# A change to a kernel

A Trainium2 kernel in raw Bass. Each change is traced through the code before it is run; then its result is given, and at the end why.

## The inputs

From the reference program:

~~~python
kernel_name = 'mk_conv_attn_hybrid_d2_conv_nchw512_r2_44bffa'
~~~

The reference program's inputs, by name, type and shape:

~~~text
x: float32 [4, 256, 32, 32]
L0_conv_wq: float32 [32, 256]
L0_conv_wk: float32 [32, 256]
L0_conv_wv: float32 [256, 256]
L0_conv_gamma: float32 [1]
L1_attn_gn_scale: float32 [256]
L1_attn_gn_bias: float32 [256]
L1_attn_w_qkv: float32 [256, 768]
L1_attn_b_qkv: float32 [768]
L1_attn_w_proj: float32 [256, 256]
L1_attn_b_proj: float32 [256]
L1_ffn_Wr: float32 [256, 8]
L1_ffn_br: float32 [8]
L1_ffn_W1: float32 [8, 256, 1024]
L1_ffn_b1: float32 [8, 1024]
L1_ffn_W2: float32 [8, 1024, 256]
L1_ffn_b2: float32 [8, 256]
~~~

## The kernel

This version passes the check below. Parts that the changes do not touch are left out, as marked.

~~~python
from contextlib import ExitStack
import numpy as np
import concourse.bass as bass
from concourse import mybir
F32 = mybir.dt.float32
F32R = mybir.dt.float32r
I32 = mybir.dt.int32
ALU = mybir.AluOpType
ACT = mybir.ActivationFunctionType
AX = mybir.AxisListType
P = 128
B, C, N = 4, 256, 1024
CT = C // P
NB = N // P
HALF = 512
D = 32
NH = C // D
HG = P // D
GROUPS = 32
E, H = 8, 1024
KC = H // P
# ... lines 22 to 27 stand in the diff
SCALE = float(1.0 / np.sqrt(D))
RSQRT_SEED = float(0x5F3759DF)
class Steps:
    def __init__(self, eng, sem, base=0):
        self.eng, self.sem, self.base, self.n = eng, sem, base, 0
    def did(self, ins):
        self.n += 1
        ins.then_inc(self.sem, 1)
    def wait(self):
        self.eng.wait_ge(self.sem, self.base + self.n)
def raw(ap):
    return ap.bitcast(F32)
def flat(bank_pair):
    return bank_pair.rearrange("p a n -> p (a n)")
# ... lines 42 to 46 left out
    for _ in range(3):
# ... lines 48 to 53 left out
class Phase:
    def __init__(self, nc, ctx, tag):
        self.nc, self.ctx, self.tag = nc, ctx, tag
    def sb(self, name, shape, dt=F32):
        return self.ctx.enter_context(self.nc.sbuf_tensor(self.tag + name, shape, dt))
    def ps(self, name, shape):
        return self.ctx.enter_context(self.nc.psum_tensor(self.tag + name, shape, F32))
    def sems(self, *names):
        got = [self.ctx.enter_context(self.nc.semaphore(self.tag + n)) for n in names]
# ... lines 63 to 65 left out
def layer_norm(nc, st, done, lnt, res, mv, var, rstd, tmp):
# ... lines 67 to 70 left out
        last = nc.vector.tensor_scalar(lnt[:, j, :], res[:, j, :], mv[:, j, 0:1], rstd[:, j:j + 1],
                                       ALU.subtract, ALU.mult)
    last.then_inc(done, 1)
# ... lines 74 to 78 left out
def turn(nc, dst, blocks, ident):
    for j in range(NB):
        last = nc.tensor.transpose(dst[:, j // 4, j % 4 * P:(j % 4 + 1) * P], blocks(j), ident[:, :])
    return last
def by_token(nc, dst, src, w, q):
    for j in range(4):
        for t in range(CT):
            last = nc.tensor.matmul(dst[:, j // 2, j % 2 * C:(j % 2 + 1) * C],
                                    src[:, t, (4 * q + j) * P:(4 * q + j + 1) * P], w[:, t, :],
# ... lines 88 to 94 stand in the diff
    def __init__(self, nc, ctx, memory):
        self.nc, self.memory, sems = nc, memory, Phase(nc, ctx, "s_")
        self.stk, self.vh = [], []
        self.slots(range(EARLY))
# ... lines 99 to 102 left out
        self.stack_in = [sems.sems(f"stack_in{s}") for s in range(SLOTS)]
        self.maxrow_in = [sems.sems(f"maxrow_in{s}") for s in range(SLOTS)]
        self.pe_max, self.pe_maxt, self.a_mrow = sems.sems("pe_max", "pe_maxt", "a_mrow")
        self.v_max, self.v_mh, self.v_split = sems.sems("v_max", "v_mh", "v_split")
    def sb(self, name, shape, dt=F32):
        return self.memory.enter_context(self.nc.sbuf_tensor("s_" + name, shape, dt, side="right"))
# ... lines 109 to 112 left out
    def loaded(self, sem_of, per, t, j):
        return sem_of[j % SLOTS], (t + j // SLOTS + 1) * per
    def load(self, sp, io, t, j):
# ... lines 116 to 118 left out
        for st, parts in zip(self.stk[s], ((q_hi, q_lo, q_hi), (k_hi, k_hi, k_lo))):
            for r, part in enumerate(parts):
                sp.dma_start(raw(st[r * D:(r + 1) * D, :]), part).then_inc(self.stack_in[s], 16)
        sp.dma_start(self.vh[s][:, :, :],
                     io["v_scr"][:, bass.ds(h, 1)].rearrange("p o (j d) -> p (o j) d", d=D)).then_inc(self.stack_in[s], 16)
    def maxima(self, pe, ps_m, g, s, nb, first=False):
        n_st, m_st = self.stk[s]
        for half in range(2):
            if not first:
                pe.wait_ge(self.v_max, 2 * g + half - 1)
            self.nc.tensor.matmul(ps_m[:, half, :], n_st[0:STACK, nb * P:(nb + 1) * P],
                                  m_st[0:STACK, half * HALF:(half + 1) * HALF], start=True, stop=True).then_inc(self.pe_max, 1)
    def block_max(self, dve, ps_m, g, k, nb):
        for half in range(2):
            dve.wait_ge(self.pe_max, 2 * g + half + 1)
            self.nc.vector.tensor_reduce(self.nmax[k][:, nb, half:half + 1], ps_m[:, half, :], AX.X, ALU.max,
                                         negate=True).then_inc(self.v_max, 1)
    def split_max(self, dve, t, j, first=False):
        h, nm, msplit = SLOTS * t + j, self.nmax[j % 2], self.msplit
        dve.wait_ge(self.v_max, 2 * NB * (h + 1))
        if not first:
            dve.wait_ge(self.pe_maxt, h)
        self.nc.vector.tensor_tensor(self.nmaxes[:, :], nm[:, :, 0], nm[:, :, 1], ALU.min).then_inc(self.v_mh, 1)
        dve.wait_ge(self.v_mh, 2 * h + 1)
        self.nc.vector.tensor_copy(msplit[:, 0:NB], self.nmaxes[:, :]).then_inc(self.v_mh, 1)
        dve.wait_ge(self.v_mh, 2 * h + 2)
        self.nc.vector.tensor_tensor(msplit[:, NB:2 * NB], self.nmaxes[:, :], raw(msplit[:, 0:NB]),
                                     ALU.subtract).then_inc(self.v_split, 1)
    def max_turn(self, pe, dst, ident, t, j):
        pe.wait_ge(self.v_split, SLOTS * t + j + 1)
        self.nc.tensor.transpose(dst[0:2 * NB, 0:P], raw(self.msplit[:, :]), ident[:, :]).then_inc(self.pe_maxt, 1)
    def next_rows(self, act, src, t, j, first=False):
        act.wait_ge(self.pe_maxt, SLOTS * t + j + 1)
        if not first:
            act.wait_ge(*self.loaded(self.maxrow_in, 32, t, j - 1))
        self.nc.scalar.activation(self.mrow[:, :], src[0:2 * NB, 0:P], ACT.Copy).then_inc(self.a_mrow, 1)
    def max_rows(self, sp, t, j):
        sp.wait_ge(self.a_mrow, SLOTS * t + j + 1)
        for part in range(2):
            sp.dma_start(raw(self.stk[j % SLOTS][0][STACK + part:STACK + part + 1, :]),
                         raw(self.mrow[part * NB:(part + 1) * NB, :])).then_inc(self.maxrow_in[j % SLOTS], 16)
def conv_phase(nc, io, keep, hd):
    with ExitStack() as ctx:
        ph = Phase(nc, ctx, "a_")
        sb, ps, sem = ph.sb, ph.ps, ph.sems
        ident, gmat = keep["ident"], sb("gmat", [P, P])
# ... lines 165 to 169 left out
        res, lnt = [sb(f"res{k}", [P, NB, C]) for k in range(2)], sb("lnt", [P, NB, C])
# ... lines 171 to 173 left out
        stk = [[sb(f"stk{k}{x}", [ROWS, N], F32R) for x in "nm"] for k in range(2)]
        expd = sb("expd", [P, NB, N])
# ... lines 176 to 181 left out
        rc, rg = sb("rc", [P, 1]), sb("rg", [P, 1])
# ... lines 183 to 187 left out
        ps_e = [ps(f"ps_e{k}", [P, 2, HALF]) for k in range(2)]
        ps_m = ps("ps_m", [P, 2, HALF])
        ps_v = ps("ps_v", [P, 2, HALF])
        turned_max, sums = ps_v[0:2 * NB, 0, 0:P], ps_m[:, 0, 0:CT]
        qk0_in, v0_in, xc_half_in = sem("qk0_in", "v0_in", "xc_half_in")
        consts_in, xc_in, stack_in, maxrow_in = sem("consts_in", "xc_in", "stack_in", "maxrow_in")
        xt_in = [sem(f"xt_in{k}") for k in range(2)]
        spilled, v_stored = sem("spilled"), hd.v_stored
        r_stored = [sem(f"r_stored{k}") for k in range(2)]
        pe_qk0, pe_v0, pe_max, pe_maxt = sem("pe_qk0", "pe_v0", "pe_max", "pe_maxt")
        pe_exp, pe_pv0, pe_lnt, pe_gn, pe_qk1, pe_v1 = sem("pe_exp", "pe_pv0", "pe_lnt", "pe_gn", "pe_qk1", "pe_v1")
        a_hi0, a_v0, a_mrow, a_exp, a_h, a_hi = sem("a_hi0", "a_v0", "a_mrow", "a_exp", "a_h", "a_hi")
        v_set, v_step, v_mh, v_lo0, v_max, v_split = sem("v_set", "v_step", "v_mh", "v_lo0", "v_max", "v_split")
# ... lines 201 to 207 stand in the diff
            (w_qk1[:, :, :, :], io["w_qk1"].rearrange("(t p) g m -> p t g m", p=P)),
            (w_v1[:, :, :], io["w_v1"].rearrange("(t p) m -> p t m", p=P)),
            (b_qk1[:, :], io["b_qk1"]), (gnw[:, :, :], io["gnw"]),
            (b_v1[:, :], io["b_v1"].partition_broadcast(P)),
# ... lines 212 to 215 left out
        with nc.Block() as block:
            @block.sync
            def _(sp):
                def image_in(b):
                    sp.dma_start(x_c[:, :, :], io["x_c"][b].rearrange("(t p) n -> p t n", p=P)).then_inc(xc_in, 16)
                def stacks(b):
                    sp.wait_ge(v_lo0, b + 1)
                    if b >= 2:
                        sp.wait_ge(pe_exp, NB * (b - 1))
                    n_st, m_st = stk[b % 2]
                    q_hi, q_lo, k_hi, k_lo = hi0[0:D, :], lo0[0:D, :], hi0[D:2 * D, :], lo0[D:2 * D, :]
                    for st, parts in ((n_st, (k_hi, k_lo, k_hi)), (m_st, (q_hi, q_hi, q_lo))):
                        for r, part in enumerate(parts):
                            sp.dma_start(raw(st[r * D:(r + 1) * D, :]), raw(part)).then_inc(stack_in, 16)
                def max_rows(b):
                    sp.wait_ge(a_mrow, b + 1)
                    for part in range(2):
                        sp.dma_start(raw(stk[b % 2][0][STACK + part:STACK + part + 1, :]),
                                     raw(mrow[part * NB:(part + 1) * NB, :])).then_inc(maxrow_in, 16)
# ... lines 235 to 282 left out
            def _(pool):
# ... lines 284 to 301 left out
            def _(act):
                def project(b):
                    act.wait_ge(pe_qk0, b + 1)
                    if b:
                        act.wait_ge(stack_in, 96 * b)
                    nc.scalar.activation(hi0[:, :], flat(ps_m[0:2 * D]), ACT.Copy).then_inc(a_hi0, 1)
# ... lines 308 to 313 left out
                def max_rows(b):
                    act.wait_ge(pe_maxt, b + 1)
                    if b:
                        act.wait_ge(maxrow_in, 32 * b)
                    nc.scalar.activation(mrow[:, :], turned_max, ACT.Copy).then_inc(a_mrow, 1)
# ... lines 319 to 326 left out
                def heads_in(b):
# ... lines 328 to 330 left out
                    for t in range(CT):
                        nc.scalar.activation(h_c[:, t, :], flat(ps_e[t]), ACT.Identity,
                                             scale=gab[:, 0, t:t + 1], bias=gab[:, 1, t:t + 1]).then_inc(a_h, 1)
# ... lines 334 to 355 left out
            def _(pe):
                def project(b):
# ... lines 358 to 384 left out
                def maxima(b, nb):
                    n_st, m_st = stk[b % 2]
                    if nb == 0:
                        pe.wait_ge(stack_in, 96 * b + 96)
                    for half in range(2):
                        if b + nb:
                            pe.wait_ge(v_max, 2 * (b * NB + nb) + half - 1)
                        nc.tensor.matmul(ps_m[:, half, :], n_st[0:STACK, nb * P:(nb + 1) * P],
                                         m_st[0:STACK, half * HALF:(half + 1) * HALF], start=True, stop=True).then_inc(pe_max, 1)
                def max_turn(b):
                    pe.wait_ge(v_split, b + 1)
                    if b == 0:
                        pe.wait_ge(a_v0, PIECES)
                    else:
                        pe.wait_ge(v_res0, NB * b - 1)
                    nc.tensor.transpose(turned_max, raw(msplit[:, :]), ident[:, :]).then_inc(pe_maxt, 1)
                def scores(b, m):
# ... lines 402 to 414 left out
                def outputs(b, j):
# ... lines 416 to 502 left out
            def _(dve):
# ... lines 504 to 510 left out
                def project(b):
                    dve.wait_ge(a_hi0, b + 1)
                    nc.vector.tensor_tensor(lo0[:, :], flat(ps_m[0:2 * D]), raw(hi0[:, :]), ALU.subtract).then_inc(v_lo0, 1)
                def block_max(b, nb):
                    for half in range(2):
                        dve.wait_ge(pe_max, 2 * (b * NB + nb) + half + 1)
                        nc.vector.tensor_reduce(nmax[b % 2][:, nb, half:half + 1], ps_m[:, half, :], AX.X, ALU.max,
                                                negate=True).then_inc(v_max, 1)
                def split_max(b):
                    dve.wait_ge(v_max, 2 * (b * NB + NB))
                    if b:
                        dve.wait_ge(pe_maxt, b)
                    nm = nmax[b % 2]
                    nc.vector.tensor_tensor(nmaxes[:, :], nm[:, :, 0], nm[:, :, 1], ALU.min).then_inc(v_mh, 1)
                    dve.wait_ge(v_mh, 2 * b + 1)
                    nc.vector.tensor_copy(msplit[:, 0:NB], nmaxes[:, :]).then_inc(v_mh, 1)
                    dve.wait_ge(v_mh, 2 * b + 2)
                    nc.vector.tensor_tensor(msplit[:, NB:2 * NB], nmaxes[:, :], raw(msplit[:, 0:NB]), ALU.subtract).then_inc(v_split, 1)
# ... lines 529 to 619 left out
                for i, (part, n) in enumerate(last_image):
                    part(B - 1, n)
                    first = sum(HEAD_BLOCKS[:i])
                    for g in range(first, first + HEAD_BLOCKS[i]):
                        hd.block_max(dve, ps_m, g, g // NB, g % NB)
                        if g == NB - 1:
                            hd.split_max(dve, 0, 0, first=True)
def head_phase(nc, io, keep, sems, hd):
    with ExitStack() as ctx:
# ... lines 629 to 651 stand in the diff
                  (keep["w_pr"][:, :, :], io["w_pr"].rearrange("(t p) m -> p t m", p=P)),
                  (keep["w_rt"][:, :, :], io["w_rt"].rearrange("(t p) m -> p t m", p=P))]
        def stream(eng, head):
            head(0, 0, first=True)
            with eng.Fori(0, HEADS // SLOTS - 1) as t:
                for j in range(1, SLOTS + 1):
                    head(t, j)
            for j in range(1, SLOTS):
                head(HEADS // SLOTS - 1, j, left=SLOTS - 1 - j)
        with nc.Block() as block:
            @block.sync
            def _(sp):
# ... lines 664 to 691 stand in the diff
                for s in range(EARLY, SLOTS):
                    nc.gpsimd.memset(raw(stk[s][1][STACK:ROWS, :]), 1.0).then_inc(g_set, 1)
                    pool.wait_ge(g_set, s - EARLY + 1)
                nc.gpsimd.memset(padding[:, 0:C], 0.0).then_inc(g_zero, 1)
                pool.dma_start(padding[:, C:C + 1].bitcast(I32), io["pad_id"]).then_inc(pad_in, 16)
# ... lines 697 to 805 stand in the diff
def rows_out(pool, io, keep, sems, b):
    done = sems["last_scattered" if b == B - 1 else "scattered"]
    for i in range(b * NB, (b + 1) * NB):
        pool.indirect_dma_start(io["xs_scr"][:, :], bass.IndirectOffsetOnAxis(ap=keep["pos"][:, i:i + 1], axis=0),
                                keep["lnt"][:, i, :], None).then_inc(done, 16)
def output_phase(nc, io, keep, sems):
# ... lines 812 to 825 stand in the diff
        pause = sb("pause", [P, 1])
        var, rstd, tmp = sb("var", [P, NB]), sb("rstd", [P, NB]), sb("tmp", [P, NB])
        ps_v = [ps(f"ps_v{k}", [P, 2, HALF]) for k in range(2)]
        ps_l = [ps(f"ps_l{k}", [P, HALF]) for k in range(2)]
        ps_r = ps("ps_r", [P, HALF])
# ... lines 831 to 839 stand in the diff
            @block.sync
            def _(sp):
                res_load(sp, io, keep, sems, 1)
# ... lines 843 to 848 left out
                sp.dma_start(keep["b1_t"][:, :, :], io["b1_t"]).then_inc(sems["bias_in"], 16)
                for b in range(B):
                    sp.wait_ge(v_res1, 2 * b + 2)
                    sp.dma_start(io["t_scr"][b * N:(b + 1) * N, :].rearrange("(j p) c -> p j c", p=P), res[b % 2][:, :, :]).then_inc(t_stored, 16)
# ... lines 853 to 856 left out
                    elif b == B - 2:
                        sp.wait_ge(t_stored, 16 * b + 16)
                        sp.wait_ge(v_l2, b + 1)
                        sp.dma_start(keep["res0"][:, :, :], io["b2"].partition_broadcast(P)).then_inc(sems["bias_in"], 16)
                sp.wait_ge(t_stored, 16 * B)
            @block.gpsimd
            def _(pool):
                pool.wait_ge(ids_in, 16)
                nc.gpsimd.tensor_copy(lnt[:, :, C].bitcast(I32), token_id[:, :]).then_inc(g_ids, 1)
                pool.wait_ge(g_ids, 1)
                for b in range(B - 1):
                    pool.wait_ge(sems["v_pos"], b + 1)
# ... lines 869 to 887 stand in the diff
                            act.wait_ge(pe_l2t, 2 * n + t + 1)
# ... lines 889 to 908 stand in the diff
                    for t in range(CT):
                        if n:
                            pe.wait_ge(a_l2t, 2 * n + t - 1)
                        for j in range(4):
                            last = nc.tensor.transpose(ps_l[t][:, j * P:(j + 1) * P],
                                                       lnt[:, b * NB + 4 * half + j, t * P:(t + 1) * P], ident[:, :])
                        last.then_inc(pe_l2t, 1)
                def route(b, half):
                    if b and half == 0:
                        pe.wait_ge(v_rt, b)
                    pe.wait_ge(a_l2t, 4 * b + 2 * half + 2)
                    for j in range(4):
                        for t in range(CT):
                            last = nc.tensor.matmul(ps_r[:, (4 * half + j) * E:(4 * half + j + 1) * E],
                                                    l2_c[:, t, j * P:(j + 1) * P], w_rt[:, t, :],
                                                    start=(t == 0), stop=(t == CT - 1))
                    last.then_inc(pe_rt, 1)
                def count(b):
                    oh = onehot[:, :, :].rearrange("p t e -> p (t e)")
                    pe.wait_ge(v_onehot, b + 1)
# ... lines 929 to 938 stand in the diff
                        project(b + 1, 0)
                    turn_norm(b, 0)
                    if b + 1 < B:
                        project(b + 1, 1)
                    if b:
# ... lines 944 to 951 stand in the diff
            def _(dve):
                dve.wait_ge(consts_in, all_consts)
                dve.wait_ge(region_in, 64)
# ... lines 955 to 959 left out
                def residual(b):
                    r = res[b % 2]
                    for q in range(2):
                        dve.wait_ge(pe_pr, 2 * b + q + 1)
                        dve.wait_ge(res_in[b % 2], 16 * (b // 2 + 1))
                        nc.vector.tensor_tensor(r[:, 4 * q:4 * q + 4, :], flat(ps_v[q]).rearrange("p (j c) -> p j c", c=C),
                                                r[:, 4 * q:4 * q + 4, :], ALU.add).then_inc(v_res1, 1)
                        dve.wait_ge(v_res1, 2 * b + q + 1)
# ... lines 968 to 972 left out
                def router(b):
                    dve.wait_ge(pe_rt, 2 * b + 2)
                    nc.vector.tensor_tensor(logits[:, :, :], ps_r[:, 0:NB * E].rearrange("p (j e) -> p j e", e=E),
                                            over_blocks(b_rt[:, :], NB), ALU.add).then_inc(v_rt, 1)
# ... lines 977 to 983 left out
                def positions(b):
# ... lines 985 to 991 left out
                    nc.vector.tensor_copy(pos[:, first:first + NB], pos_f[:, :]).then_inc(sems["v_pos"], 1)
                    dve.wait_ge(sems["v_pos"], b + 1)
# ... lines 994 to 1001 left out
def expert_phase(nc, io, keep, sems):
    with ExitStack() as ctx:
        def sb(name, shape, dt=F32):
            return ctx.enter_context(nc.sbuf_tensor(name, shape, dt))
        def ps(name, shape):
            return ctx.enter_context(nc.psum_tensor(name, shape, F32))
        def sem(name):
            return ctx.enter_context(nc.semaphore(name))
        w2, prior = keep["w2"], keep["prior"]
        ident = keep["ident"]
        expert_no, region, steps128, tile_no = (keep[n] for n, _ in TABLE_CONSTS)
        b1_t, b2_all = keep["b1_t"], keep["res0"]
        count, ntile, end = sb("count", [P, E]), sb("ntile", [P, E]), sb("end", [P, E])
        base = [sb(f"base{k}", [P, E]) for k in range(2)]
        over = sb("over", [P, E, TB])
        tiled, tiled2 = sb("tiled", [P, TILES, E]), sb("tiled2", [P, TILES, E])
        pad_pos = sb("pad_pos", [P, E], I32)
        start, start_i = sb("start", [P, TILES]), sb("start_i", [P, TILES], I32)
        texp, texp_i = sb("texp", [P, TILES]), sb("texp_i", [P, TILES], I32)
# ... lines 1021 to 1027 stand in the diff
        ps_h = [ps(f"ps_h{k}", [P, 2, HALF]) for k in range(2)]
        ps_x, ps_y = ps("ps_x", [P, HALF]), ps("ps_y", [P, HALF])
        consts_in, bias_in = sems["table_in"], sems["bias_in"]
        scattered, last_scattered = sems["scattered"], sems["last_scattered"]
        xs_in, g_taken = sem("xs_in"), sem("g_taken")
        t_in, out_stored, g_ids = sem("t_in"), sem("out_stored"), sem("g_ids")
        g_pause, padded = sem("g_pause"), sem("padded")
        v_step, v_pad, v_start = sem("v_step2"), sem("v_pad"), sem("v_start")
        w1_in = [sem(f"w1_in{k}") for k in range(2)]
        v_experts, v_xs, v_biased, v_rows, v_ys = sem("v_experts"), sem("v_xs"), sem("v_biased"), sem("v_rows"), sem("v_ys")
        pe_xs, pe_hid, pe_ys = sem("pe_xs"), sem("pe_hid"), sem("pe_ys")
        a_gelu = sem("a_gelu")
# ... lines 1040 to 1047 left out
        with nc.Block() as block:
            @block.sync
            def _(sp):
                sp.wait_ge(v_pad, 1)
                for e in range(E):
                    row = sp.value_load(pad_pos[0:1, e:e + 1], min_val=0, max_val=E * REGION - P)
                    sp.dma_start(io["xs_scr"][bass.ds(row, P), :], keep["padding"][:, :]).then_inc(padded, 16)
# ... lines 1055 to 1082 left out
            def _(pool):
                nc.gpsimd.memset(pause[:, :], 0.0).then_inc(g_pause, 1)
                pool.wait_ge(sems["v_pos"], B)
                rows_out(pool, io, keep, sems, B - 1)
                pool.wait_ge(g_pause, 1)
                pool.wait_ge(sems["zeroed"], 16)
# ... lines 1089 to 1113 left out
                def done(i, last=False):
# ... lines 1115 to 1132 left out
            def _(dve):
# ... lines 1134 to 1201 left out
            def _(pe):
                pe.wait_ge(consts_in, all_consts)
                pe.wait_ge(sems["w_in"], 16 * E)
# ... lines 1205 to 1246 left out
            def _(act):
                def gelu(i, k, first=False):
                    act.wait_ge(v_biased, i + 1)
                    if not first:
                        act.wait_ge(pe_ys, i - 1)
                    nc.scalar.activation(hid_t[k].rearrange("p k n -> p (k n)"), flat(ps_h[k]), ACT.Gelu).then_inc(a_gelu, 1)
                def tile(i, parity=0, first=False, next_tile=True, ahead=True):
                    if next_tile:
                        gelu(i + 1, 1 - parity, first)
                gelu(0, 0, first=True)
# ... lines 1257 to 1263 stand in the diff
        def kept(names):
            return {n: ctx.enter_context(nc.sbuf_tensor(n, shape, F32)) for n, shape in names}
        keep = kept((("ident", [P, P]), ("res0", [P, NB, C])))
        during_heads = ctx.enter_context(ExitStack())
# ... lines 1268 to 1279 stand in the diff
                           ("b1_t", [P, E, KC])) + TABLE_CONSTS))
        keep["pos"] = ctx.enter_context(nc.sbuf_tensor("pos", [P, TB], I32))
        output_phase(nc, io, keep, sems)
        expert_phase(nc, io, keep, sems)
def kernel(**inputs):
# ... lines 1285 to 1289 left out
    get = lambda n: _np.asarray(inputs[n])
# ... lines 1291 to 1294 left out
    arrays = {
        "x_c": x, "x_t": x.transpose(0, 2, 1),
        "w_qk0": _np.concatenate([get("L0_conv_wq"), get("L0_conv_wk")]).T, "w_v0": get("L0_conv_wv").T,
        "gamma": get("L0_conv_gamma"),
        "w_qk1": wqkv[:, :, 0:2].reshape(C, 2, HG, 2, D).transpose(0, 1, 3, 2, 4).reshape(C, 4, P),
        "b_qk1": bqkv[:, 0:2].reshape(2, HG, 2, D).transpose(0, 2, 1, 3).reshape(4, P).T,
        "w_v1": wqkv[:, :, 2].reshape(C, C), "b_v1": bqkv[:, 2].reshape(C),
# ... lines 1302 to 1308 stand in the diff
        "expert_rev": _np.tile(_np.arange(E, 0, -1, dtype=f), (P, 1)),
        "expert_no": _np.tile(_np.arange(E, dtype=f), (P, 1)), "region": _np.tile(_np.arange(E, dtype=f) * REGION, (P, 1)),
        "steps128": _np.tile(_np.arange(TB, dtype=f) * P, (P, 1)),
        "token_id": (part[:, None] + P * _np.arange(TB)[None, :]).astype(_np.int32),
        "pad_id": (B * N + part[:, None]).astype(_np.int32),
# ... lines 1314 to 1316 left out
    feed, io = {}, {}
# ... lines 1318 to 1320 left out
        io[name] = nc.dram_tensor(f"in_{name}", a.shape, _mybir.dt.from_np(a.dtype), kind="ExternalInput").ap()
# ... lines 1322 to 1326 left out
~~~

## The check

Each version is built for the chip and then run in the instruction-level simulator with its race detector on. The run must end, and the outputs must be finite and agree with the reference within bounds. A version can fail by a data race, a semaphore race, a deadlock, NaN or inf, wrong values, a read of memory that it has not written, or a refusal by the build. The simulator fills memory that was never written with NaN and refuses most reads of bytes that still belong to an earlier tile.

## Change 1, to the kernel above

~~~diff
--- before.py
+++ after.py
@@ -22,6 +22,8 @@
 TB = B * NB
 TILES = TB + E - 1
 REGION = TB * P + P
+QUARTER = N // 4
+ADDED = 6
 STACK = 3 * D
 ROWS = STACK + 2
 LN_EPS, GN_EPS = 1e-5, 1e-5
@@ -88,7 +90,7 @@
                                     start=(t == 0), stop=(t == CT - 1))
     return last
 SLOTS = HG
-LEAD = NB + NB // 2
+LEAD = 2 * NB - 2
 EARLY = 2
 STACK_DMAS = 7
 class Heads:
@@ -201,7 +203,7 @@
         v_res0, v_ln, v_gst, v_gd1, v_gdev, v_gab = sem("v_res0", "v_ln", "v_gst", "v_gd1", "v_gdev", "v_gab")
         v_lo, v_v1, v_sums, g_res = sem("v_lo", "v_v1", "v_sums", "g_res")
         PIECES = 4
-        HEAD_BLOCKS = (2, 2, 2, 1, 1, 1, 1, 1, 1)
+        HEAD_BLOCKS = (2, 2, 2, 2, 2, 1, 1, 1, 1)
         assert sum(HEAD_BLOCKS) == LEAD
         consts = [
             (ident[:, :], io["ident"]), (gmat[:, :], io["gmat"]),
@@ -629,23 +631,20 @@
         ph = Phase(nc, ctx, "h_")
         sb, ps, sem = ph.sb, ph.ps, ph.sems
         HEADS = B * NH
-        LAG = 2
-        RING = 4
         ident, ones, spare_ones = keep["ident"], sb("ones", [P, D]), sb("spare_ones", [P, D])
         hd.slots(range(EARLY, SLOTS))
-        stk, vh = hd.stk, hd.vh
-        expd = sb("expd", [P, RING, N])
-        osum = sb("osum", [P, HALF])
-        outh = [keep[f"outh{k}"] for k in range(2)]
+        stk, vh, vals = hd.stk, hd.vh, keep["vals"]
+        expd = sb("expd", [P, NB, N])
+        added = [sb(f"added{k}", [P, N]) for k in range(2)]
+        outh, rc = [sb(f"outh{k}", [P, QUARTER]) for k in range(2)], sb("rc", [P, QUARTER])
         padding = keep["padding"]
-        rc8 = [sb(f"rc8{k}", [P, 2, 4]) for k in range(2)]
         ps_m = ps("ps_m", [P, 2, HALF])
         ps_e = [ps(f"ps_e{k}", [P, 2, HALF]) for k in range(2)]
         ps_o = [ps(f"ps_o{k}", [P, HALF]) for k in range(2)]
         stack_in, maxrow_in = hd.stack_in, hd.maxrow_in
         out_stored = [sems[f"o_stored{k}"] for k in range(2)]
-        pe_exp, pe_pv, pe_ot = sem("pe_exp", "pe_pv", "pe_ot")
-        a_exp, a_o = sem("a_exp", "a_o")
+        pe_exp, pe_pv, pe_sum = sem("pe_exp", "pe_pv", "pe_sum")
+        a_exp, g_add = sem("a_exp", "g_add")
         v_rc, v_norm = sem("v_rc", "v_norm")
         g_set, g_zero, pad_in = sem("g_set", "g_zero", "pad_in")
         consts = [(keep["b_rt"][:, :], io["b_rt"].partition_broadcast(P)),
@@ -664,28 +663,30 @@
                 for k, tile in enumerate((ones, spare_ones)):
                     sp.dma_start(tile[:, :], io["allones"][:, 0:D]).then_inc(out_stored[k], 16)
                 def store(t, j):
-                    h = SLOTS * t + j
-                    sp.wait_ge(v_norm, h + 1)
-                    sp.dma_start(io["o_scr"][bass.ds(t + j // HG, 1), :, :, j % HG * D:(j % HG + 1) * D].rearrange("o p j d -> p (o j) d"),
-                                 outh[j % 2][:, :, :]).then_inc(out_stored[j % 2], 16)
+                    sp.wait_ge(v_norm, SLOTS * t + j + 2)
+                    for q in range(4):
+                        sp.dma_start(vals[j * D:(j + 1) * D, bass.ds(t, 1), q * QUARTER:(q + 1) * QUARTER].rearrange("p o c -> p (o c)"),
+                                     outh[j % 2][q * D:(q + 1) * D, :]).then_inc(out_stored[j % 2], 16)
                 def head(t, j, first=False, left=SLOTS):
                     h = SLOTS * t + j
+                    if left >= 1:
+                        hd.max_rows(sp, t, j + 1)
                     if not first:
                         if left >= SLOTS - 1:
                             sp.wait_ge(pe_exp, NB * h)
                             sp.wait_ge(pe_pv, NB * h)
                             hd.load(sp, io, t, j + SLOTS - 1)
                         store(t, j - 1)
-                    if left >= 1:
-                        hd.max_rows(sp, t, j + 1)
+                        if j == 2:
+                            sp.dma_start(keep["w2"][:, bass.ds(t, 1)].rearrange("p o k m -> p (o k m)"),
+                                         io["w2"][bass.ds(t, 1)].rearrange("o p m -> (o p) m")).then_inc(sems["w_in"], 16)
                 for j in range(EARLY, SLOTS):
                     hd.load(sp, io, 0, j)
                 sp.wait_ge(hd.v_stored, 16 * B)
-                stream(sp, head)
                 for dst, src in consts:
                     sp.dma_start(dst, src).then_inc(sems["consts_in"], 16)
-                vals_load(sp, io, keep, sems, 0)
                 res_load(sp, io, keep, sems, 0)
+                stream(sp, head)
                 store(HEADS // SLOTS - 1, SLOTS - 1)
             @block.gpsimd
             def _(pool):
@@ -697,109 +698,119 @@
                 pool.wait_ge(g_zero, 1)
                 pool.wait_ge(pad_in, 16)
                 pool.dma_start(io["t_scr"][B * N:B * N + P, :], padding[:, 0:C]).then_inc(sems["zeroed"], 16)
-                for e in range(E):
-                    pool.wait_ge(pe_exp, NB * (3 * e + 2))
-                    pool.dma_start(keep["w2"][:, e], io["w2"][e].rearrange("(k p) m -> p k m", p=P)).then_inc(sems["w_in"], 16)
+                def head(t, j, first=False, left=SLOTS):
+                    h, total = SLOTS * t + j, added[j % 2]
+                    for m in range(1, ADDED):
+                        pool.wait_ge(a_exp, NB * h + m + 1)
+                        if m == 1:
+                            if not first:
+                                pool.wait_ge(pe_sum, h)
+                        else:
+                            pool.wait_ge(g_add, (ADDED - 1) * h + m - 1)
+                        nc.gpsimd.tensor_tensor(total[:, :], (expd[:, 0, :] if m == 1 else total[:, :]), expd[:, m, :],
+                                                ALU.add).then_inc(g_add, 1)
+                stream(pool, head)
             @block.scalar
             def _(act):
-                def outputs(t, j):
-                    h = SLOTS * t + j
-                    act.wait_ge(pe_pv, NB * h + NB)
-                    act.wait_ge(pe_ot, h + 1)
-                    nc.scalar.activation(osum[:, :], ps_o[j % 2][:, :], ACT.Copy).then_inc(a_o, 1)
                 def head(t, j, first=False, left=SLOTS):
                     h = SLOTS * t + j
                     for m in range(NB):
                         act.wait_ge(pe_exp, NB * h + m + 1)
-                        if not first or m >= RING:
-                            act.wait_ge(pe_pv, NB * h + m - RING + 1)
-                        nc.scalar.activation(expd[:, m % RING, :], flat(ps_e[m % 2]), ACT.Exp, scale=SCALE).then_inc(a_exp, 1)
-                        if m == 1 and not first:
-                            outputs(t, j - 1)
-                        if m == 4 and left >= 1:
-                            hd.next_rows(act, ps_o[(j + 1) % 2], t, j + 1)
+                        if not first:
+                            act.wait_ge(pe_pv, NB * (h - 1) + m + 1)
+                            if m < ADDED:
+                                act.wait_ge(g_add, (ADDED - 1) * (h - 1) + max(m, 1))
+                        nc.scalar.activation(expd[:, m, :], flat(ps_e[m % 2]), ACT.Exp, scale=SCALE).then_inc(a_exp, 1)
+                        if m == 2 and left >= 1:
+                            hd.next_rows(act, ps_o[j % 2], t, j + 1)
                 stream(act, head)
-                outputs(HEADS // SLOTS - 1, SLOTS - 1)
             @block.tensor
             def _(pe):
-                nc.tensor.transpose(ps_o[1][:, 0:P], ident[:, :], ident[:, :]).then_inc(pe_ot, 1)
+                nc.tensor.transpose(ps_o[1][:, 0:P], ident[:, :], ident[:, :]).then_inc(pe_sum, 1)
                 def scores(s, m):
                     n_st, m_st = stk[s]
                     for half in range(2):
                         last = nc.tensor.matmul(ps_e[m % 2][:, half, :], m_st[:, m * P:(m + 1) * P],
                                                 n_st[:, half * HALF:(half + 1) * HALF], start=True, stop=True)
                     last.then_inc(pe_exp, 1)
-                def outputs(t, j):
-                    pe.wait_ge(a_o, SLOTS * t + j + 1)
+                def values(j, m):
                     for q in range(4):
-                        last = nc.tensor.transpose(ps_o[j % 2][:, q * P:(q + 1) * P], osum[:, q * P:(q + 1) * P], ident[:, :])
-                    last.then_inc(pe_ot, 1)
-                def values(s, k, m):
-                    for half in range(2):
-                        for kind, w in enumerate((vh[s][:, m, :], ones[:, :])):
-                            c = (2 * half + kind) * D
-                            mm = nc.tensor.matmul(ps_o[k][c:c + D, :], w, expd[:, m % RING, half * HALF:(half + 1) * HALF],
-                                                  start=(m == 0), stop=(m == NB - 1))
-                    mm.then_inc(pe_pv, 1)
+                        mm = nc.tensor.matmul(ps_o[j % 2][q * D:(q + 1) * D, 0:QUARTER], vh[j % SLOTS][:, m, :],
+                                              expd[:, m, q * QUARTER:(q + 1) * QUARTER], start=(m == 0), stop=(m == NB - 1))
+                    if m < ADDED:
+                        mm.then_inc(pe_pv, 1)
+                def sums(j, e, done, last=False):
+                    for q in range(4):
+                        mm = nc.tensor.matmul(ps_o[j % 2][q * D:(q + 1) * D, QUARTER:2 * QUARTER], ones[:, :],
+                                              e[:, q * QUARTER:(q + 1) * QUARTER], start=False, stop=last, skip_group_check=True)
+                    mm.then_inc(done, 1)
+                def tail(j):
+                    for m in range(ADDED, NB):
+                        values(j, m)
+                    for m in range(ADDED, NB):
+                        sums(j, expd[:, m, :], pe_pv)
+                def all_sums(t, j):
+                    pe.wait_ge(g_add, (ADDED - 1) * (SLOTS * t + j + 1))
+                    sums(j, added[j % 2], pe_sum, last=True)
+                def head(t, j, first=False, left=SLOTS):
+                    h = SLOTS * t + j
+                    for c in range(NB // 2):
+                        for i in (2 * c, 2 * c + 1):
+                            if i == 0:
+                                pe.wait_ge(*hd.loaded(maxrow_in, 32, t, j))
+                            if not (first and i < 2):
+                                pe.wait_ge(a_exp, NB * h + i - 1)
+                            scores(j % SLOTS, i)
+                            ahead = 1 if i < 2 else 2
+                            if left >= ahead:
+                                if i == 2:
+                                    if first:
+                                        pe.wait_ge(g_set, SLOTS - EARLY)
+                                    pe.wait_ge(*hd.loaded(stack_in, 16 * STACK_DMAS, t, j + 2))
+                                hd.maxima(pe, ps_m, NB * h + LEAD + i, (j + ahead) % SLOTS, (i + LEAD) % NB)
+                        if c == 0:
+                            if not first:
+                                tail(j - 1)
+                                pe.wait_ge(v_norm, h)
+                            if left >= 1:
+                                hd.max_turn(pe, ps_o[j % 2], ident, t, j + 1)
+                        else:
+                            if c == 1:
+                                if first:
+                                    pe.wait_ge(out_stored[0], 16)
+                                if left >= 1:
+                                    pe.wait_ge(hd.a_mrow, h + 2)
+                            for m in (2 * c - 2, 2 * c - 1):
+                                values(j, m)
+                            if c == 1 and not first:
+                                all_sums(t, j - 1)
+                stream(pe, head)
+                pe.wait_ge(a_exp, NB * HEADS)
+                tail(SLOTS - 1)
+                all_sums(HEADS // SLOTS - 1, SLOTS - 1)
+            @block.vector
+            def _(dve):
+                nc.vector.memset(rc[:, :], 0.0).then_inc(v_norm, 1)
+                def norm(t, j):
+                    h, got = SLOTS * t + j, ps_o[j % 2]
+                    dve.wait_ge(pe_sum, h + 2)
+                    dve.wait_ge(v_norm, h + 1)
+                    nc.vector.reciprocal(rc[:, :], got[:, QUARTER:2 * QUARTER]).then_inc(v_rc, 1)
+                    dve.wait_ge(v_rc, h + 1)
+                    dve.wait_ge(out_stored[j % 2], 16 + 64 * (SLOTS // 2 * t + j // 2))
+                    nc.vector.tensor_tensor(outh[j % 2][:, :], got[:, 0:QUARTER], rc[:, :], ALU.mult).then_inc(v_norm, 1)
                 def head(t, j, first=False, left=SLOTS):
                     h = SLOTS * t + j
                     for i in range(NB):
-                        if i == 0:
-                            pe.wait_ge(*hd.loaded(maxrow_in, 32, t, j))
-                        if not (first and i < 2):
-                            pe.wait_ge(a_exp, NB * h + i - 1)
-                        scores(j % SLOTS, i)
-                        ahead = 1 if i < NB // 2 else 2
+                        ahead = 1 if i < 2 else 2
                         if left >= ahead:
-                            if i == NB // 2:
-                                if first:
-                                    pe.wait_ge(g_set, SLOTS - EARLY)
-                                pe.wait_ge(*hd.loaded(stack_in, 16 * STACK_DMAS, t, j + 2))
-                            hd.maxima(pe, ps_m, NB * h + LEAD + i, (j + ahead) % SLOTS, (i + NB // 2) % NB)
-                        if first and i == LAG:
-                            pe.wait_ge(out_stored[0], 16)
-                        if not (first and i < LAG):
-                            values(j % SLOTS if i >= LAG else (j - 1) % SLOTS,
-                                   j % 2 if i >= LAG else (j - 1) % 2, (i - LAG) % NB)
-                        if i == 3 and not first:
-                            outputs(t, j - 1)
-                        if i == 4 and left >= 1:
-                            if not first:
-                                pe.wait_ge(v_norm, h)
-                            hd.max_turn(pe, ps_o[(j + 1) % 2], ident, t, j + 1)
-                stream(pe, head)
-                for m in range(NB - LAG, NB):
-                    pe.wait_ge(a_exp, NB * (HEADS - 1) + m + 1)
-                    values(SLOTS - 1, 1, m)
-                outputs(HEADS // SLOTS - 1, SLOTS - 1)
-            @block.vector
-            def _(dve):
-                def norm(t, j):
-                    h = SLOTS * t + j
-                    dve.wait_ge(pe_ot, h + 2)
-                    turned = ps_o[j % 2][:, :].rearrange("p (t a k d) -> p a t k d", t=4, a=2, k=2)
-                    nc.vector.reciprocal(rc8[j % 2][:, :, :], turned[:, :, :, 1, 0]).then_inc(v_rc, 1)
-                    dve.wait_ge(v_rc, h + 1)
-                    dve.wait_ge(out_stored[j % 2], 16 * (SLOTS // 2 * t + j // 2 + 1))
-                    nc.vector.tensor_tensor(outh[j % 2][:, :, :].rearrange("p (a t) d -> p a t d", a=2),
-                                            turned[:, :, :, 0, :],
-                                            rc8[j % 2][:, :, :].rearrange("p a (t o) -> p a t o", o=1).to_broadcast([P, 2, 4, D]),
-                                            ALU.mult).then_inc(v_norm, 1)
-                def head(t, j, first=False, left=SLOTS):
-                    h = SLOTS * t + j
-                    for i in range(NB):
-                        ahead = 1 if i < NB // 2 else 2
-                        if left >= ahead:
-                            hd.block_max(dve, ps_m, NB * h + LEAD + i, (j + ahead) % 2, (i + NB // 2) % NB)
-                        if i == 3:
-                            if left >= 1:
-                                hd.split_max(dve, t, j + 1)
-                            if not first:
-                                norm(t, j - 1)
+                            hd.block_max(dve, ps_m, NB * h + LEAD + i, (j + ahead) % 2, (i + LEAD) % NB)
+                        if i == 1 and left >= 1:
+                            hd.split_max(dve, t, j + 1)
+                        if i == 4 and not first:
+                            norm(t, j - 1)
                 stream(dve, head)
                 norm(HEADS // SLOTS - 1, SLOTS - 1)
-def vals_load(sp, io, keep, sems, b):
-    sp.dma_start(keep["vals_t"][:, :, :, :], io["o_scr"][b * CT:(b + 1) * CT].rearrange("t p j c -> p t j c")).then_inc(sems["vals_in"], 16)
 def res_load(sp, io, keep, sems, b):
     sp.dma_start(keep[f"res{b % 2}"][:, :, :], io["r_scr"][b].rearrange("(j p) c -> p j c", p=P)).then_inc(sems[f"res_in{b % 2}"], 16)
 TABLE_CONSTS = (("expert_no", [P, E]), ("region", [P, E]), ("steps128", [P, TB]), ("tile_no", [P, TILES]))
@@ -812,14 +823,14 @@
     with ExitStack() as ctx:
         ph = Phase(nc, ctx, "c_")
         sb, ps, sem = ph.sb, ph.ps, ph.sems
-        ident, b_rt, w_pr, w_rt, vals_t, lnt = (keep[n] for n in ("ident", "b_rt", "w_pr", "w_rt", "vals_t", "lnt"))
+        ident, b_rt, w_pr, w_rt, vals, lnt = (keep[n] for n in ("ident", "b_rt", "w_pr", "w_rt", "vals", "lnt"))
         token_id = sb("token_id", [P, TB], I32)
         before, allones = sb("before", [P, P]), sb("allones", [P, P])
         expert_rev, logits = sb("expert_rev", [P, E]), sb("logits", [P, NB, E])
         onehot, work, work2 = sb("onehot", [P, NB, E]), sb("work", [P, NB, E]), sb("work2", [P, NB, E])
         top, pos_f = sb("top", [P, NB]), sb("pos_f", [P, NB])
         pos, prior = keep["pos"], keep["prior"]
-        vals_c, l2_c = sb("vals_c", [P, CT, N]), sb("l2_c", [P, CT, HALF])
+        l2_c = sb("l2_c", [P, CT, HALF])
         keep["res1"] = sb("res1", [P, NB, C])
         res = [keep["res0"], keep["res1"]]
         bst, mv = sb("bst", [P, NB, 6]), sb("mv", [P, NB, 2])
@@ -831,9 +842,8 @@
         ps_k = ps("ps_k", [P, 2, NB, E])
         t_stored, ids_in, g_ids, region_in = sem("t_stored", "ids_in", "g_ids", "region_in")
         v_onehot, pe_count = sem("v_onehot", "pe_count")
-        consts_in, vals_in, res_in = sems["consts_in"], sems["vals_in"], [sems[f"res_in{k}"] for k in range(2)]
-        pe_vt, pe_pr, pe_l2t, pe_rt = sem("pe_vt", "pe_pr", "pe_l2t", "pe_rt")
-        a_vt, a_l2t = sem("a_vt", "a_l2t")
+        consts_in, res_in = sems["consts_in"], [sems[f"res_in{k}"] for k in range(2)]
+        pe_pr, pe_l2t, pe_rt, a_l2t = sem("pe_pr", "pe_l2t", "pe_rt", "a_l2t")
         v_step, v_res1, v_l2, v_rt = sem("v_step", "v_res1", "v_l2", "v_rt")
         all_consts = 16 * 3
         with nc.Block() as block:
@@ -869,19 +879,6 @@
                     rows_out(pool, io, keep, sems, b)
             @block.scalar
             def _(act):
-                def outputs(b):
-                    for t in range(CT):
-                        act.wait_ge(pe_vt, CT * b + t + 1)
-                        if b:
-                            act.wait_ge(pe_pr, 2 * b)
-                        nc.scalar.activation(vals_c[:, t, :], flat(ps_v[t]), ACT.Copy).then_inc(a_vt, 1)
-                    if b + 1 == B - 1:
-                        for k in range(2):
-                            act.wait_ge(sems[f"o_stored{k}"], 16 * (B * NH // 2 + 1))
-                    if b + 1 < B:
-                        vals_load(act, io, keep, sems, b + 1)
-                outputs(0)
-                outputs(1)
                 for b in range(B):
                     for n in range(2 * b, 2 * b + 2):
                         for t in range(CT):
@@ -889,20 +886,16 @@
                             if n:
                                 act.wait_ge(pe_rt, n)
                             nc.scalar.activation(l2_c[:, t, :], ps_l[t][:, :], ACT.Copy).then_inc(a_l2t, 1)
-                    if b + 2 < B:
-                        outputs(b + 2)
             @block.tensor
             def _(pe):
                 pe.wait_ge(consts_in, all_consts)
-                def turn_vals(b):
-                    pe.wait_ge(vals_in, 16 * b + 16)
+                def project(b, q):
+                    if b == B - 1 and q == 0:
+                        for k in range(2):
+                            pe.wait_ge(sems[f"o_stored{k}"], 16 + 64 * B * NH // 2)
                     if b:
-                        pe.wait_ge(v_res1, 2 * b)
-                    for t in range(CT):
-                        turn(nc, ps_v[t], lambda j: vals_t[:, t, j, :], ident).then_inc(pe_vt, 1)
-                def project(b, q):
-                    pe.wait_ge(a_vt, CT * b + CT)
-                    by_token(nc, ps_v[q], vals_c, w_pr, q).then_inc(pe_pr, 1)
+                        pe.wait_ge(v_res1, 2 * b + q - 1)
+                    by_token(nc, ps_v[q], vals[:, b * CT:(b + 1) * CT, :], w_pr, q).then_inc(pe_pr, 1)
                 def turn_norm(b, half):
                     n = 2 * b + half
                     pe.wait_ge(v_l2, b + 1)
@@ -929,10 +922,8 @@
                     for n, w in enumerate((before, allones)):
                         last = nc.tensor.matmul(ps_k[:, n, :, :].rearrange("p t e -> p (t e)"), w[:, :], oh, start=True, stop=True)
                     last.then_inc(pe_count, 1)
-                turn_vals(0)
                 project(0, 0)
                 project(0, 1)
-                turn_vals(1)
                 pe.wait_ge(region_in, 64)
                 for b in range(B):
                     if b + 1 < B:
@@ -944,8 +935,6 @@
                         count(b - 1)
                     route(b, 0)
                     turn_norm(b, 1)
-                    if b + 2 < B:
-                        turn_vals(b + 2)
                     route(b, 1)
                 count(B - 1)
             @block.vector
@@ -1021,7 +1010,7 @@
         xs, xs_c = sb("xs", [P, C + 1]), sb("xs_c", [P, CT, P])
         w1_now = [keep["lnt"][:, :, :].rearrange("p t c -> p (t c)")[:, k * CT * H:(k + 1) * CT * H].rearrange("p (t h) -> p t h", h=H)
                   for k in range(2)]
-        hid_t = [keep["vals_t"][:, k, :, :] for k in range(2)]
+        hid_t = [keep["vals"][:, k, :].rearrange("p (k n) -> p k n", n=P) for k in range(2)]
         ys = sb("ys", [P, C])
         ids, id_in, id_out = sb("ids", [P, TILES], I32), sb("id_in", [P, 1], I32), sb("id_out", [P, 1], I32)
         t_rows, pause = sb("t_rows", [P, C]), sb("pause", [P, 5])
@@ -1257,7 +1246,7 @@
                 tiles(act, tile)
 def program(nc, io):
     for n, shape in (("qk_scr", [2, 2, B * NH, D, N]),
-                     ("v_scr", [P, B * NH, NB * D]), ("o_scr", [B * CT, P, NB, P]),
+                     ("v_scr", [P, B * NH, NB * D]),
                      ("r_scr", [B, N, C]), ("t_scr", [B * N + P, C]), ("xs_scr", [E * REGION, C + 1])):
         io[n] = nc.dram_tensor(n, shape, F32, kind="Internal").ap()
     with ExitStack() as ctx:
@@ -1268,12 +1257,11 @@
         heads = Heads(nc, ctx, during_heads)
         conv_phase(nc, io, keep, heads)
         sems = {n: ctx.enter_context(nc.semaphore(n)) for n in (
-            "zeroed", "w_in", "scattered", "last_scattered", "v_pos", "consts_in", "vals_in", "res_in0", "res_in1",
+            "zeroed", "w_in", "scattered", "last_scattered", "v_pos", "consts_in", "res_in0", "res_in1",
             "table_in", "bias_in", "o_stored0", "o_stored1")}
-        keep.update(kept((("w2", [P, E, KC, C]), ("padding", [P, C + 1]),
-                           ("outh0", [P, NB, D]), ("outh1", [P, NB, D]))))
+        keep.update(kept((("w2", [P, E, KC, C]), ("padding", [P, C + 1]))))
         keep.update(kept((("b_rt", [P, E]), ("w_pr", [P, CT, C]), ("w_rt", [P, CT, E]),
-                          ("vals_t", [P, CT, NB, P]))))
+                          ("vals", [P, B * CT, N]))))
         head_phase(nc, io, keep, sems, heads)
         during_heads.close()
         keep.update(kept((("lnt", [P, TB, C + 1]), ("prior", [P, TB + 1, E]),
@@ -1302,7 +1290,7 @@
         "gnw": _np.stack([get("L1_attn_gn_scale").reshape(CT, P), get("L1_attn_gn_bias").reshape(CT, P)], -1).transpose(1, 0, 2),
         "w_pr": get("L1_attn_w_proj"), "b_pr": get("L1_attn_b_proj"),
         "w_rt": get("L1_ffn_Wr"), "b_rt": get("L1_ffn_br"),
-        "w1": get("L1_ffn_W1"), "b1_t": get("L1_ffn_b1").reshape(E, KC, P).transpose(2, 0, 1), "w2": get("L1_ffn_W2"), "b2": get("L1_ffn_b2"),
+        "w1": get("L1_ffn_W1"), "b1_t": get("L1_ffn_b1").reshape(E, KC, P).transpose(2, 0, 1), "w2": get("L1_ffn_W2").reshape(E, KC, P, C).transpose(0, 2, 1, 3).reshape(E, P, KC * C), "b2": get("L1_ffn_b2"),
         "ident": _np.eye(P, dtype=f),
         "gmat": (part[:, None] // (C // GROUPS) == part[None, :] // (C // GROUPS)).astype(f) / f(C // GROUPS),
         "before": (part[:, None] < part[None, :]).astype(f), "allones": _np.ones((P, P), f),
~~~

### Trace

1. Hunks in order.
 - Constants: `QUARTER` = 256, `ADDED` = 6, `LEAD` 12 to 14.
 - `HEAD_BLOCKS` becomes (2,2,2,2,2,1,1,1,1).
 - Head phase buffers: `expd` grows to 8 blocks; `added` x2, `rc` and local `outh` are new; `osum`, `rc8` and the ring go; semaphores `pe_sum`, `g_add` replace `pe_ot`, `a_o`.
 - SP: stores go to SBUF `vals` in four DMAs, `max_rows` moves first, `w2` loads move from Pool, constants and `res_load` move ahead of the stream.
 - Pool: five running adds per head.
 - ACT, PE and DVE head loops are rewritten over `ps_o`.
 - Output phase: `vals_t`, `vals_c`, `turn_vals` and the ACT copies go; `project` reads `vals`.
 - Expert phase: `hid_t` views `vals`. `o_scr` goes; `w2` is re-laid on the host.

2. Do the lead blocks join up? 2·5+4 = 14 satisfies the assert. The conv phase does g = 0..13: head 0 whole, head 1 blocks 0..5. Head 0 then does g = 14, 15 with nb = 6, 7 of head 1, and from i=2 g = 16 with nb = 0 of head 2. Both PE and DVE use `ahead = 1 if i < 2`. `split_max` at i=1 waits `v_max` 16(h+2), exactly what block 8h+15 brings. At h=30, left=1 gives head 31 blocks 6 and 7 only; at h=31 none. The conv-phase PE consumer of `HEAD_BLOCKS` is left out; the printed DVE loop derives everything from the tuple.

3. `pe_pv` count: `values` for m=0..5 gives 6, the two tail `sums` give 2, so 8 per head. ACT reuses `expd[:, m, :]` after `NB * (h - 1) + m + 1`. For m=3 that is `values(h-1,3)`; for m=6 it is sums of block 6, issued after both tail values; for m=7 it is 8h. PE matmuls complete in program order, so each read is finished. Pool's reads: add 1 reads blocks 0 and 1, add m reads block m; the wait `5(h-1)+max(m,1)` matches for m=0..5, and Pool never reads 6 or 7. The reuse is closed on both readers.

4. Pool adds. m=1 waits `a_exp` 8h+2, covering blocks 0 and 1. m=2 waits `g_add` 5h+1, m=5 waits 5h+4: each in-place read follows the previous completion. `added[j % 2]` was last read by `all_sums` of h-2, whose increment makes `pe_sum` h (one from the dummy transpose); Pool waits h. At h=1 the wait of 1 is met by the dummy, and `added[1]` has no earlier user. All operands are fp32 SBUF, which GpSimd may access.

5. PE reads of `expd`: at c=1 the last wait was `a_exp` 8h+2, covering m=0,1; c=2 has 8h+4; c=3 has 8h+6. The next head's i=1 wait is 8h+8, covering the tail; the final tail waits 256. Scores overwrite `ps_e[i%2]` after 8h+i-1, the exp two blocks earlier.

6. Do the sums lose or inherit data, having `start=False` always? The Trainium skill's PSUM page says a first matmul clears the bits of the whole bank on the quadrants it writes. `values(j,0)` uses start=True on each of quadrants 0..3 in the same `ps_o` bank, before any sum of that head. The first sum finds columns 256..511 clear and overwrites; block 7 and `added` accumulate. No second start reaches that bank before `norm`: `max_turn` into `ps_o[j%2]` precedes `values(j,0)`, and the next use of this bank is two heads later. All 128 partitions and 512 columns are written before DVE reads them.

7. Bank sharing. `max_turn` for h+1 writes `ps_o[j%2]` after `v_norm` h, meaning norm(h-2) is done (memset counts 1, norm of head h makes h+2). ACT reads the turned rows, and PE waits `a_mrow` h+2 before `values(j,0)` writes there. norm(h-1) reads the other bank after `pe_sum` h+1; PE next writes it only after `v_norm` h+1. The pairs are ordered.

8. Deadlock, middle head h. PE c=0 needs exps of h-1, then `v_split` h+2. DVE i=0,1 need the maxima just issued; norm(h-2) lies in DVE head h-1 and needs `all_sums` from PE head h-1. PE c=1 needs `a_mrow`, which ACT gives after exp 2, needing scores 2 (issued at i=2), `pe_pv` of head h-1 and its add 2. That add needs `pe_sum` h-1, given in PE head h-2. ACT exps 6 and 7 need tail(h-1), already issued in c=0. SP serves `max_rows` first, then store(h-1), which needs norm(h-1) from DVE i=4. Rows for h+1 thus never depend on that store. Stack h+2 was loaded in SP head h-1. No cycle appears.

9. Does moving `max_rows` ahead expose old row reads? Rows for h+1 land in the slot of head h-3; SP waited `pe_exp` 8(h-2) in iteration h-2. Closed by that earlier iteration.

10. Stores: four DMAs of 16 per head, and norm waits 16+64·(h//2) on its parity. Every earlier same-parity DMA must be complete, and later ones need this norm, so no partial sum can satisfy it. The destination is partitions (h%4)·32, plane h//4, columns 256q, matching quadrants. `project` at b=3 waits 16+1024 = 1040 on both: 16 stores each. Heads 0..23, read by b=0..2, are covered because norms 30 and 31 waited for stores 28 and 29.

11. `w2`: j==2 occurs once for each t = 0..7, 8 increments of 16, as PE's `16 * E` expects. The host array [E, P, KC·C] matches `[P, E, KC, C]`. SBUF offsets now carry a loop variable; the Trainium skill's DMA page gives the SBUF base a DGE table entry, and partitions stay in dim 0.

12. Output phase removed waits on PE: `a_vt`, `vals_in`, old `v_res1`. `project(b,q)` now waits `v_res1` 2b+q-1, the residual read of that very `ps_v[q]`. `consts_in` 48 still covers `w_pr`. The early `res_load` reads `r_scr[0]`; its conv-side completion wait is left out. `hid_t` is reshaped to [P, 8, 128], the old shape.

13. Space: heads hold about 64 (`w2`) + 32 (`vals`) + 32 (`expd`) + 36 (stacks, `vh`) + 8 (`added`) + 8 (`res0`) plus some 8 KiB, near 188 against about 208 usable. PSUM stays at 2+4+2 banks. `norm` has one PSUM tensor input per instruction.

14. No fault is found. The riskiest new access is the `start=False` sums in a bank shared with values, closed by `start=(m == 0)` on all four quadrants, with `pe.wait_ge(hd.a_mrow, h + 2)` before it. The remaining doubt lies in unseen conv lines and the builder's treatment of dynamic SBUF destinations. The forecast is a pass.

Verdict before the run: it passes the check (chance of passing: 84 in 100).

### Result

The version failed with a data race.

~~~text
RaceCondition: Single-core race (core 0)
WRITE(c_res1) without proper synchronization with prior op READ(h_outh0) that updates o_stored0 to 992, but this WRITE only waited on o_stored0 >= 976. Both are SDMA packets (numbered per (queue, engine) ring, over the whole run, in the order their producers registered them): prior is packets on HWDGE queue of SP (qSPDynamicHW) engines 0,1,2,3,4,5,6,7,8,9,10,11,12,13,14,15 (#506 on engine 0); current is packets on HWDGE queue of SP (qSPDynamicHW) engines 0,1,2,3,4,5,6,7,8,9,10,11,12,13,14,15 (#514 on engine 0): the two DMAs spray these bytes over their engines differently (or the simulator doe [cut]
Prior Instruction I-2675 :  SP DMACopy wait:S[h_v_norm]>=32 out=[dt.float32@vals_set+531456:[[8192, 32], [1, 256]]] in=[dt.float32@h_outh0_set:[[256, 32], [1, 256]]] queue=qSPDynamicHW mode=Copy oob_is_err=True cce_op=AluOpType.bypass single_packet=False ant_dge_precooked=False  update:S[o_stored0]+=16
Current Instruction I-5078 :  SP DMACopy out=[dt.float32@c_res1_set:[[2048, 128], [256, 8], [1, 256]]] in=[dt.float32@r_scr_set+262144:[[256, 128], [32768, 8], [1, 256]]] queue=qSPDynamicHW mode=Copy oob_is_err=True cce_op=AluOpType.bypass single_packet=False ant_dge_precooked=True  update:S[res_in1]+=16
~~~

## Trying a fix

The write is `res_load(sp, io, keep, sems, 1)`, first on SP in the output phase, into `c_res1`. The prior read is a store of `h_outh0`: its `v_norm` wait of 32 is SLOTS·7+2+2, so head 30, and its update to 992 is the first of four after 976 = 16+64·15, the count `norm` of head 30 awaited. The message is cut in its remark on engines. Formerly `outh` lived in `keep`; the line `outh, rc = [sb(f"outh{k}", ...` frees it with the head phase, and `c_res1` takes its bytes. The 1040 waits stand only on PE, in `project(B - 1, 0)`, too late for SP. A repair must finish both parities' stores before the phase frees them; `outh1` (head 31) has the same gap. A wait needs no added space, unlike returning `outh` to `keep`.

~~~diff
--- before.py
+++ after.py
@@ -689,4 +689,6 @@
                 stream(sp, head)
                 store(HEADS // SLOTS - 1, SLOTS - 1)
+                for k in range(2):
+                    sp.wait_ge(out_stored[k], 16 + 64 * B * NH // 2)
             @block.gpsimd
             def _(pool):
~~~

Each parity gets one initial 16 and 16 heads of 64, hence 1040; every increment is issued before the wait, so it can be met. SP then enters the output phase with all reads of `outh0` and `outh1` complete, before `c_res1` is written. No space or semaphore is added. The remaining risk is a later fault that this race hid, in the output or expert phase with the new `vals` and `w2` layouts; those counts appear sound, so a pass is likelier. Chance of passing: 85 in 100.

The patched version passed the check.

The run confirms that waiting for 1040 on both parities closes the race; it does not test the `outh1` wait alone, and the patched version was not run on a chip. The patch cures the fault. It gives up the overlap of the last stores with SP's first output-phase load. "A repair must finish both parities' stores" is too strong: keeping `outh` in `keep`, as before the change, would protect the bytes too.

## Why change 1 failed

The deciding rule is the Trainium skill's DMA page: nothing orders DMAs across the 16 engines, and only the full completion count shows that a DMA is done. Within one ring a later write does come after an earlier read, but the store covers 32 partitions and the load 128, so their packets for the same bytes can be on different engines. Sharing the SP queue therefore does not help.

On hardware the same overlap could give wrong values, since a late store could copy residual data into `vals`; this was not run on a chip.

The trace in hindsight. Step 1 recorded "local `outh`" as new, but no step asked when its bytes become free. Step 10 checked only the stores' destination and the reuse by `norm`. Its "`project` at b=3 waits 16+1024 = 1040" is a right count, but that wait protects readers of `vals`, not the source buffer, and nothing makes SP wait for it before `res_load(..., 1)`. Step 13 counted space without lifetimes.

The printed code shows the gap: the diff deletes `outh0` and `outh1` from `kept`, SP ends the head phase on a `store` with no wait for completion, and its next block starts with a load into the newly allocated `res1`.

Step 14's "No fault is found" and its forecast of a pass are false. It placed the remaining doubt in unseen conv lines and dynamic SBUF destinations, while the fault was in printed lines.

To carry over. When a change lets later allocations reuse the bytes of a buffer that DMAs read or write, check that the first write to those bytes, on whatever engine, is ordered after full semaphore counts that show every one of those DMAs done, or, against an earlier DMA's read, that it is a later DMA's write with the packets for the same bytes within one ring; a wait placed for the destination's reader may come too late.
